# A change to a kernel

A Trainium2 kernel in raw Bass. Each change is traced through the code before it is run; then its result is given, and at the end why.

## The inputs

From the reference program:

~~~python
kernel_name = 'mk_adaln_ffn_d1_seqx_r4_045ed9'
_drawn_inputs = setup_inputs
def setup_inputs(seed: int=0):
    np.random.seed(seed)
    _w = jnp.asarray
    def _rec_inputs():
        import jax
        import jax.numpy as jnp
        _rk = jax.random.key(seed)
        x = -1.394e-06 + 0.9999 * jax.random.normal(jax.random.fold_in(_rk, 1), (64, 64, 512), jnp.float32)
        _lenS = 64 - jax.random.randint(jax.random.fold_in(_rk, 7), (64,), 0, max(1, 64 // 4) + 1, jnp.int32)
        _lenS2 = 64 - jax.random.randint(jax.random.fold_in(_rk, 8), (64,), 0, max(1, 64 // 4) + 1, jnp.int32)
        cond_2048 = -0.00499425 + 1.0058 * jax.random.normal(jax.random.fold_in(_rk, 11), (64, 512), jnp.float32)
        return (x, cond_2048)
    x, cond_2048 = _rec_inputs()
    def _L0_cond_setup():
        import jax, jax.numpy as jnp
        import numpy as np
        B, T, D = (16, 128, 512)
        key = jax.random.key(seed)
        k0, k1, k2, k3 = jax.random.split(key, 4)
        scale = 1.0 / np.sqrt(D)
        return {'initial_state': jax.random.normal(k0, (B, D), jnp.float32), 'inputs': jax.random.normal(k1, (B, T, D), jnp.float32), 'W_ih': jax.random.normal(k2, (D, 3 * D), jnp.float32) * scale, 'W_hh': jax.random.normal(k3, (D, 3 * D), jnp.float32) * scale, 'b_ih': jnp.zeros((3 * D,), jnp.float32), 'b_hh': jnp.zeros((3 * D,), jnp.float32)}
    _L0_cond_all = _L0_cond_setup()
    _L0_cond_in = {k: v for k, v in _L0_cond_all.items() if k in ('W_ih', 'W_hh', 'b_ih', 'b_hh')}
    del _L0_cond_all
    def _L0_ffn_setup():
        import jax, jax.numpy as jnp
        import numpy as np
        EPS = 1e-07
        def per_token_quant_int8(x, eps=EPS):
            absmax = jnp.max(jnp.abs(x), axis=-1, keepdims=True)
            scale = jnp.maximum(absmax, eps) / 127.0
            q = jnp.clip(jnp.round(x / scale), -128, 127).astype(jnp.int8)
            return (q, scale)
        key = jax.random.key(seed)
        k1, k2, k3, k4 = jax.random.split(key, 4)
        B, S, IN, OUT = (4, 1024, 512, 512)
        x = jax.random.normal(k1, (B, S, IN), dtype=jnp.float32)
        weight = jax.random.randint(k2, (OUT, IN), -127, 128, dtype=jnp.int32).astype(jnp.int8)
        w_scale = jax.random.uniform(k3, (OUT, 1), dtype=jnp.float32) * 0.01 + 0.0001
        bias = jax.random.normal(k4, (OUT,), dtype=jnp.float32)
        return {'x': x, 'weight': weight, 'w_scale': w_scale, 'bias': bias}
    _L0_ffn_all = _L0_ffn_setup()
    _L0_ffn_in = {k: v for k, v in _L0_ffn_all.items() if k in ('weight', 'w_scale', 'bias')}
    del _L0_ffn_all
    return {'x': x, 'cond_2048': cond_2048, 'L0_cond_W_ih': _L0_cond_in['W_ih'], 'L0_cond_W_hh': _L0_cond_in['W_hh'], 'L0_cond_b_ih': _L0_cond_in['b_ih'], 'L0_cond_b_hh': _L0_cond_in['b_hh'], 'L0_ffn_weight': _L0_ffn_in['weight'], 'L0_ffn_w_scale': _L0_ffn_in['w_scale'], 'L0_ffn_bias': _L0_ffn_in['bias']}
def setup_inputs(seed=0):
    import zlib
    import numpy as np
    out = dict(_drawn_inputs(seed))
    spreads = {'L0_cond_b_ih': (0.0, 0.1), 'L0_cond_b_hh': (0.0, 0.1)}
    factors = {}
    for name, (base, spread) in spreads.items():
        noise = np.random.default_rng([zlib.crc32(name.encode()), seed]).standard_normal(out[name].shape)
        drawn = base * np.exp(spread * noise) if base else spread * noise
        out[name] = jnp.asarray(drawn.astype(out[name].dtype))
    for name, factor in factors.items():
        out[name] = (out[name] * factor).astype(out[name].dtype)
    return out
~~~

## The kernel

This version passes the check below. Parts that the changes do not touch are left out, as marked.

~~~python
from contextlib import ExitStack
import concourse.bass as bass
from concourse import mybir
def gru_int8_kernel(nc, x_cols, x, cond, W_ih, W_hh, b_ih, b_hh, weight_t, w_scale, ffn_bias, out):
    F32, F32R = mybir.dt.float32, mybir.dt.float32r
    BF16, F16 = mybir.dt.bfloat16, mybir.dt.float16
    I8, I32 = mybir.dt.int8, mybir.dt.int32
    ALU, ACT = mybir.AluOpType, mybir.ActivationFunctionType
    AXIS_X = mybir.AxisListType.X
    B, T, D = x.shape
    P = 128
    K = D // P
    HALF = D // 2
    G = 3 * D
    RZ = 2 * HALF
    PAIRS = T // 2
    BODY = 4
    TRIPS = T // BODY
    FILL = 2
    RING = BODY
    N0 = 2 * RZ
    EPS, QMAX = 1e-7, 127.0
    MAGIC = 1.5 * 2.0 ** 23
    ctx = ExitStack()
    with ctx:
        def sb(name, shape, dt=F32):
            return ctx.enter_context(nc.sbuf_tensor(name, shape, dt))
        def bank(name):
            return ctx.enter_context(nc.psum_tensor(name, [P, 512], F32))
        def sem(name):
            return ctx.enter_context(nc.semaphore(name))
# ... lines 32 to 36 left out
        ffn_w = sb("ffn_w", [P, K, D], BF16)
# ... lines 38 to 40 left out
        warm = sb("warm", [P, 4 * P], BF16)
        wscale_row = sb("wscale_row", [P, D])
        fbias_row = sb("fbias_row", [P, D])
        ident = sb("ident", [P, P])
# ... lines 45 to 50 left out
        hT = sb("hT", [P, RING, K, B])
        rz = sb("rz", [P, RZ])
        omz = sb("omz", [P, HALF])
        zh = sb("zh", [P, HALF])
        absmax = sb("absmax", [P, 1])
        absmax_other = sb("absmax_other", [P, 1])
        scale = sb("scale", [P, 2, 1])
        inv = sb("inv", [P, 1])
        inv_wide = sb("inv_wide", [P, P])
        scaled = sb("scaled", [P, K, P])
        rounded = sb("rounded", [P, K, P])
        q = sb("q", [P, K, P], BF16)
        acc_scaled = sb("acc_scaled", [P, D])
# ... lines 64 to 71 stand in the diff
        def gi_bank(p, i):
            if isinstance(p, int) and p == 1 and i < 2:
                return (ps_ffn, ps_tok)[i]
            return ps_gi[i]
        gate = ps_n[:, HALF:]
        wih_loaded = [sem(f"wih_loaded{piece}") for piece in range(3 * K)]
        whh_rz_loaded = [sem(f"whh_rz_loaded{k}") for k in range(K)]
        whh_n_loaded = [sem(f"whh_n_loaded{k}") for k in range(K)]
        biases_loaded, h0_loaded = sem("biases_loaded"), sem("h0_loaded")
        ffn_consts_loaded, w8_loaded = sem("ffn_consts_loaded"), sem("w8_loaded")
        zeroed, ident_ready = sem("zeroed"), sem("ident_ready")
        warm_ready, x0_lo_ready = sem("warm_ready"), sem("x0_lo_ready")
# ... lines 84 to 87 left out
        gi_done = [sem(f"gi_done{i}") for i in range(3)]
        gi_used = [sem(f"gi_used{i}") for i in range(3)]
        rz_done, n_done = sem("rz_done"), sem("n_done")
        rz_pre_ready, rz_ready = sem("rz_pre_ready"), sem("rz_ready")
        hn_b_ready, r_hn_ready = sem("hn_b_ready"), sem("r_hn_ready")
        n_pre_ready, n_ready = sem("n_pre_ready"), sem("n_ready")
        omz_ready, zh_ready = sem("omz_ready"), sem("zh_ready")
        omz_n_ready, h_ready = sem("omz_n_ready"), sem("h_ready")
        hT_done, hT_ready = sem("hT_done"), sem("hT_ready")
        absmax_ready, absmax_other_ready = sem("absmax_ready"), sem("absmax_other_ready")
        scale_ready, inv_ready, inv_wide_ready = sem("scale_ready"), sem("inv_ready"), sem("inv_wide_ready")
# ... lines 99 to 106 stand in the diff
            if not (isinstance(count, int) and count <= 0):
# ... lines 108 to 123 stand in the diff
            if is_pair(p):
                eng.wait_ge(acc_scaled_ready, p + 1)
                wait(eng, y_ready, p)
                eng.tensor_tensor(ffn16[:], acc_scaled[:], fbias_row[:], ALU.add).then_inc(ffn16_ready, 1)
                eng.wait_ge(ffn16_ready, p + 1)
                eng.wait_ge(x_tok_loaded[s], 16 * (p - s) + 32)
                wait(eng, y_stored[s], 16 * (p - s))
                eng.tensor_tensor(y_tok[:, s], x_tok[:, s], ffn16[:], ALU.add).then_inc(y_ready, 1)
        block = ctx.enter_context(nc.Block())
        @block.sync
        def _(sp):
# ... lines 135 to 144 left out
            def load_x_tok(p, s):
                if is_pair(p):
                    wait(sp, y_ready, p - 1)
                    for t2 in range(2):
                        sp.dma_start(x_tok[t2 * B:(t2 + 1) * B, s], x_steps[bass.ds(2 * p + t2, 1)]
                                     ).then_inc(x_tok_loaded[s], 16)
            def store_y(p, s):
                if is_pair(p):
                    sp.wait_ge(y_ready, p + 1)
                    for t2 in range(2):
                        sp.dma_start(out_steps[bass.ds(2 * p + t2, 1)], y_tok[t2 * B:(t2 + 1) * B, s]
                                     ).then_inc(y_stored[s], 16)
            load_x(0, 0)
            for piece in range(1, 3 * K):
                k, cols = piece // 3, slice((piece % 3) * RZ, (piece % 3 + 1) * RZ)
# ... lines 160 to 165 left out
            for vec, tile in ((b_ih, bias_rzn), (b_hh, bias_hh)):
                gates = vec.rearrange("(a g h c) -> h a g c", a=1, g=3, h=2)
                for half in range(2):
                    sp.dma_start(tile[half * B:(half + 1) * B].rearrange("p (g c) -> p g c", g=3),
                                 gates[half].broadcast_to([B, 3, HALF])).then_inc(biases_loaded, 16)
            for j in range(2):
                for k in (j, 2 + j):
                    sp.dma_start(whh[:, k, 0:N0], W_hh[k * P:(k + 1) * P, 0:N0]).then_inc(whh_rz_loaded[k], 16)
            for j in range(2):
                for k in (j, 2 + j):
                    sp.dma_start(whh[:, k, N0:], W_hh[k * P:(k + 1) * P, N0:]).then_inc(whh_n_loaded[k], 16)
            load_x(2, 0)
            sp.dma_start(ffn_w8[:], weight_t.rearrange("(k p) n -> p k n", p=P)).then_inc(w8_loaded, 16)
            sp.dma_start(wscale_row[:], w_scale.rearrange("n a -> a n").broadcast_to([P, D])
                         ).then_inc(ffn_consts_loaded, 16)
# ... lines 181 to 186 stand in the diff
                        load_x(pair + 2, s)
# ... lines 188 to 203 stand in the diff
            pool.wait_ge(zeroed, 1)
            pool.affine_select(out=ident[:], in_=ident[:], compare_op=ALU.not_equal, fill=1.0, base=0,
                               pattern=[[-1, P]], channel_multiplier=1).then_inc(ident_ready, 1)
            def split_x_lo(p, s):
                if is_pair(p):
                    wait(pool, gi_done[2], p - 1)
                    pool.wait_ge(x_hi_ready, p + 1)
                    pool.tensor_tensor(x_lo[:, s], x_raw[:, s], x_hi[:, s].bitcast(F32), ALU.subtract
# ... lines 212 to 218 left out
            def body(trip):
                for s in range(BODY):
                    t = BODY * trip + s
                    pair, ps = 2 * trip + s // 2, s // 2
                    wait(pool, h_ready, t)
                    pool.wait_ge(rz_ready, t + 1)
                    pool.tensor_tensor(zh[:], rz[:, HALF:RZ], h[:, s % 2], ALU.mult).then_inc(zh_ready, 1)
                    pool.tensor_scalar(omz[:], rz[:, HALF:RZ], -1.0, 1.0, ALU.mult, ALU.add
                                       ).then_inc(omz_ready, 1)
                    if s % 2 == 0:
                        split_x_lo(pair + 2, ps)
# ... lines 230 to 236 stand in the diff
                if is_pair(p):
# ... lines 238 to 243 stand in the diff
                               ).then_inc(hT_ready, 1)
            act.dma_start(wih[:, 0, 0:RZ], W_ih[0:P, 0:RZ]).then_inc(wih_loaded[0], 16)
            split_x_hi(0, 0)
            for piece in range(3 * K):
                k, cols = piece // 3, slice((piece % 3) * RZ, (piece % 3 + 1) * RZ)
                act.wait_ge(wih_loaded[piece], 16)
                act.activation(wih_hi[:, k, cols], wih[:, k, cols], ACT.Copy).then_inc(wih_hi_ready, 1)
# ... lines 251 to 253 left out
            def body(trip):
                for s in range(BODY):
                    t = BODY * trip + s
                    pair = 2 * trip + s // 2
                    act.wait_ge(rz_pre_ready, t + 1)
# ... lines 259 to 269 stand in the diff
        @block.vector
        def _(dve):
            dve.memset(warm[:], 1.0).then_inc(warm_ready, 1)
            dve.memset(ones[:], 1.0)
            dve.wait_ge(x_hi_ready, 1)
            dve.tensor_tensor(x_lo[:, 0], x_raw[:, 0], x_hi[:, 0].bitcast(F32), ALU.subtract
                              ).then_inc(x0_lo_ready, 1)
            for piece in range(3 * K):
                k, cols = piece // 3, slice((piece % 3) * RZ, (piece % 3 + 1) * RZ)
                dve.wait_ge(wih_hi_ready, piece + 1)
                dve.tensor_tensor(wih_lo[:, k, cols], wih[:, k, cols], wih_hi[:, k, cols].bitcast(F32), ALU.subtract
                                  ).then_inc(wih_lo_ready, 1)
            dve.wait_ge(biases_ready, 1)
            def take_gi(p, ps, i):
                if not is_pair(p):
                    return
                dve.wait_ge(gi_done[i], p + 1)
                for t2 in range(2):
                    tok = slice(t2 * B, (t2 + 1) * B)
                    for half in ((i,) if i < 2 else (0, 1)):
                        rows = slice(half * B, (half + 1) * B)
                        cols = slice(0, RZ) if i < 2 else slice(RZ, 3 * HALF)
                        src = gi_bank(p, i)[tok, 0:RZ] if i < 2 else gi_bank(p, i)[tok, half * HALF:(half + 1) * HALF]
                        last = dve.tensor_tensor(gi[rows, ps, t2, cols], src, bias_rzn[rows, cols], ALU.add)
                last.then_inc(gi_used[i], 1)
            def row_max(u, buf, t2, ps):
                if not isinstance(u, int) or u >= 0:
                    own, other = slice(t2 * B, (t2 + 1) * B), slice((1 - t2) * B, (2 - t2) * B)
                    dve.wait_ge(h_ready, u + 1)
                    dve.tensor_reduce(absmax[:], h[:, buf], AXIS_X, ALU.max, apply_absolute_value=True
                                      ).then_inc(absmax_ready, 1)
                    dve.wait_ge(absmax_ready, u + 1)
                    dve.tensor_scalar(absmax_other[own], absmax[other], EPS, None, ALU.max
                                      ).then_inc(absmax_other_ready, 1)
                    dve.wait_ge(absmax_other_ready, u + 1)
                    dve.tensor_scalar(scale[own, ps], absmax[own], absmax_other[own], 1.0 / QMAX, ALU.max, ALU.mult
                                      ).then_inc(scale_ready, 1)
            def invert(p, ps, rows, u, nth):
                if is_pair(p):
                    dve.wait_ge(scale_ready, u + 1)
                    dve.reciprocal(inv[rows], scale[rows, ps]).then_inc(inv_ready, 1)
                    dve.wait_ge(inv_ready, nth + 1)
# ... lines 312 to 333 stand in the diff
                    dve.wait_ge(inv_cols_done, p + 1)
                    wait(dve, rounded_ready, p)
                    for t2 in range(2):
                        tok = slice(t2 * B, (t2 + 1) * B)
                        last = dve.tensor_tensor(scaled[:, :, tok], hT[:, slots[t2]],
                                                 ps_tok[:, tok].rearrange("p (a b) -> p a b", a=1
                                                                          ).broadcast_to([P, K, B]), ALU.mult)
                    last.then_inc(scaled_ready, 1)
                    dve.wait_ge(scaled_ready, p + 1)
                    dve.tensor_scalar(rounded[:], scaled[:], MAGIC, MAGIC + 127.0, ALU.add, ALU.min
                                      ).then_inc(rounded_ready, 1)
                    dve.wait_ge(rounded_ready, p + 1)
                    wait(dve, ffn_done, p)
                    dve.tensor_scalar(q[:], rounded[:], MAGIC - 128.0, MAGIC, ALU.max, ALU.subtract
                                      ).then_inc(q_ready, 1)
            def scale_acc(p, ps):
                if is_pair(p):
                    dve.wait_ge(ffn_done, p + 1)
                    wait(dve, ffn16_ready, p)
                    dve.scalar_tensor_tensor(acc_scaled[:], ps_ffn[:], scale[:, ps], wscale_row[:],
                                             ALU.mult, ALU.mult).then_inc(acc_scaled_ready, 1)
            for i in (2, 0, 1):
                take_gi(0, 0, i)
            def body(trip):
# ... lines 358 to 378 stand in the diff
                    dve.wait_ge(hn_b_ready, t + 1)
                    dve.wait_ge(rz_ready, t + 1)
                    dve.tensor_tensor(gate, gate, rz[:, 0:HALF], ALU.mult).then_inc(r_hn_ready, 1)
                    dve.wait_ge(r_hn_ready, t + 1)
                    dve.wait_ge(gi_used[2], pair + 1)
                    dve.tensor_tensor(gate, gate, gi[:, ps, t2, RZ:], ALU.add
# ... lines 385 to 392 stand in the diff
                    dve.wait_ge(omz_n_ready, t + 1)
                    dve.wait_ge(zh_ready, t + 1)
                    dve.tensor_tensor(h[:, (s + 1) % 2], gate, zh[:], ALU.add).then_inc(h_ready, 1)
                    if isinstance(t, int) and t == 0:
                        dve.wait_ge(w8_loaded, 16)
                        dve.tensor_copy(ffn_w[:].rearrange("p k n -> p (k n)"),
# ... lines 399 to 422 stand in the diff
            def gi_matmuls(p, ps, i, k_range):
                if not is_pair(p):
                    return
                if k_range[0] == 0:
                    if gi_bank(p, i) is ps_gi[i]:
                        wait(pe, gi_used[i], p)
                    pe.wait_ge(x_lo_ready, p)
                cols = slice(i * RZ, (i + 1) * RZ)
                for k in k_range:
                    for part, (xs, ws) in enumerate(PARTS):
                        last = pe.matmul(gi_bank(p, i)[:], xs[:, ps, k], ws[:, k, cols],
                                         start=(k == 0 and part == 0), stop=(k == K - 1 and part == 2))
                if k_range[-1] == K - 1:
                    last.then_inc(gi_done[i], 1)
            def transpose_h(t_next, buf):
                for j in range(2):
                    last = pe.transpose(ps_hT[:, j * P:(j + 1) * P], h[:, buf, j * P:(j + 1) * P], ident[:])
                last.then_inc(hT_done, 1)
            chunks = [(j, half, 2 * half + j) for j in range(2) for half in range(2)]
            def h_products(slot, first):
                for i, (j, kh, k) in enumerate(chunks):
                    if first:
                        pe.wait_ge(whh_rz_loaded[k], 16)
                    for half in range(2):
                        last = pe.matmul(ps_rz[half * B:(half + 1) * B, :], hT[:, slot, 2 * j + kh],
                                         whh[:, k, half * RZ:(half + 1) * RZ], start=(i == 0), stop=(i == K - 1))
                last.then_inc(rz_done, 1)
                for i, (j, kh, k) in enumerate(chunks):
                    if first:
                        pe.wait_ge(whh_n_loaded[k], 16)
                    for half in range(2):
                        last = pe.matmul(ps_n[half * B:(half + 1) * B, 0:HALF], hT[:, slot, 2 * j + kh],
                                         whh[:, k, N0 + half * HALF:N0 + (half + 1) * HALF],
                                         start=(i == 0), stop=(i == K - 1))
                last.then_inc(n_done, 1)
            def transpose_inv(p, nth, cols):
                if is_pair(p):
                    pe.wait_ge(inv_wide_ready, nth + 1)
                    pe.transpose(cols[:, 0:P], inv_wide[:], ident[:]).then_inc(inv_cols_done, 1)
            def ffn_products(p):
                if is_pair(p):
                    pe.wait_ge(q_ready, p + 1)
                    wait(pe, acc_scaled_ready, p)
# ... lines 466 to 471 stand in the diff
                last = pe.matmul(ps_gi[i][:], xs[:, 0, k], ws[:, k, i * RZ:(i + 1) * RZ],
                                 start=(k == 0 and part == 0), stop=(k == K - 1 and part == 2))
                if k == K - 1 and part == 2:
                    last.then_inc(gi_done[i], 1)
            pe.wait_ge(warm_ready, 1)
            for _ in range(WARM):
                pe.matmul(ps_ffn[:], warm[:, 0:P], warm[:], start=True, stop=True)
# ... lines 479 to 494 left out
            gi_matmuls(1, 1, 2, range(1))
            def body(trip):
                for s in range(BODY):
                    t = BODY * trip + s
                    pair, ps, t2 = 2 * trip + s // 2, s // 2, s % 2
                    pe.wait_ge(hT_ready, t + 1)
                    h_products(s, isinstance(t, int) and t == 0)
                    if isinstance(t, int) and t == 0:
                        gi_matmuls(1, 1, 2, range(1, K))
                        gi_matmuls(2, 0, 0, range(1))
# ... lines 505 to 540 stand in the diff
    import concourse.bacc as bacc
    from concourse.bass_utils import run_bass_kernel_spmd
    b, t, d = x.shape
    x_cols = np.ascontiguousarray(
        np.asarray(x).reshape(b, t // 2, 2, d // 128, 128).transpose(1, 4, 3, 2, 0)).reshape(t // 2, 128, -1)
    weight_t = np.ascontiguousarray(np.asarray(L0_ffn_weight).T).view(np.int32)
# ... lines 547 to 563 left out
~~~

## The check

Each version is built for the chip and then run in the instruction-level simulator with its race detector on. The run must end, and the outputs must be finite and agree with the reference within bounds. A version can fail by a data race, a semaphore race, a deadlock, NaN or inf, wrong values, a read of memory that it has not written, or a refusal by the build. The simulator fills memory that was never written with NaN and refuses most reads of bytes that still belong to an earlier tile.

## Change 1, to the kernel above

~~~diff
--- before.py
+++ after.py
@@ -64,8 +64,20 @@
         ffn16 = sb("ffn16", [P, D], F16)
         x_tok = sb("x_tok", [P, 2, D])
         y_tok = sb("y_tok", [P, 2, D])
-        tail_acc = sb("tail_acc", [P, D])
-        tail_ffn16 = sb("tail_ffn16", [P, D], F16)
+        wscale_half = sb("wscale_half", [P, HALF])
+        fbias_half = sb("fbias_half", [P, HALF])
+        tail_x = sb("tail_x", [P, 2, HALF])
+        tail_y = sb("tail_y", [P, 2, HALF])
+        tail_absmax = sb("tail_absmax", [P, 2, 1])
+        tail_other = sb("tail_other", [P, 2, 1])
+        tail_scale = sb("tail_scale", [P, 2, 1])
+        tail_inv = sb("tail_inv", [P, 2, 1])
+        tail_clipped = sb("tail_clipped", [P, HALF])
+        tail_rounded = sb("tail_rounded", [P, 2, HALF])
+        tail_qT = sb("tail_qT", [P, 2, 2, P], BF16)
+        tail_acc = sb("tail_acc", [P, HALF])
+        tail_scaled = sb("tail_scaled", [P, HALF])
+        tail_ffn16 = sb("tail_ffn16", [P, 2, HALF], F16)
         ps_rz, ps_n, ps_hT = bank("ps_rz"), bank("ps_n"), bank("ps_hT")
         ps_gi = [bank("ps_gi_rz0"), bank("ps_gi_rz1"), bank("ps_gi_n")]
         ps_tok, ps_ffn = bank("ps_tok"), bank("ps_ffn")
@@ -99,8 +111,16 @@
         inv_cols_done, scaled_ready = sem("inv_cols_done"), sem("scaled_ready")
         rounded_ready, q_ready, ffn_done = sem("rounded_ready"), sem("q_ready"), sem("ffn_done")
         acc_scaled_ready, ffn16_ready, y_ready = sem("acc_scaled_ready"), sem("ffn16_ready"), sem("y_ready")
-        tail_acc_ready, tail_ffn16_ready, tail_y_ready = sem("tail_acc_ready"), sem("tail_ffn16_ready"), sem("tail_y_ready")
-        tail_ffn_done = [sem("tail_ffn_done0"), sem("tail_ffn_done1")]
+        halves_loaded, tail_x_loaded = sem("halves_loaded"), sem("tail_x_loaded")
+        tail_absmax_ready, tail_other_ready = sem("tail_absmax_ready"), sem("tail_other_ready")
+        tail_scale_ready, tail_inv_ready = sem("tail_scale_ready"), sem("tail_inv_ready")
+        tail_clipped_ready, tail_rounded_ready = sem("tail_clipped_ready"), sem("tail_rounded_ready")
+        tail_qT_done, tail_qT_ready, tail_ffn_done = sem("tail_qT_done"), sem("tail_qT_ready"), sem("tail_ffn_done")
+        tail_acc_ready, tail_scaled_ready = sem("tail_acc_ready"), sem("tail_scaled_ready")
+        tail_x1_ready, last_acc_ready, last_ffn16_ready = sem("tail_x1_ready"), sem("last_acc_ready"), sem("last_ffn16_ready")
+        tail0_ffn16_ready, tail0_y_ready = sem("tail0_ffn16_ready"), sem("tail0_y_ready")
+        tail1_acc_ready, tail1_ffn16_ready, tail1_y_ready = sem("tail1_acc_ready"), sem("tail1_ffn16_ready"), sem("tail1_y_ready")
+        last_y_ready, tail_stored = sem("last_y_ready"), sem("tail_stored")
         x_tok_loaded = [sem("x_tok_loaded0"), sem("x_tok_loaded1")]
         y_stored = [sem("y_stored0"), sem("y_stored1")]
         def wait(eng, semaphore, count):
@@ -108,16 +128,18 @@
                 eng.wait_ge(semaphore, count)
         LAST = PAIRS - 1
         WARM = 9
-        def is_last(trip):
-            return isinstance(trip, int) and trip == TRIPS - 1
+        def is_step(t, which):
+            return isinstance(t, int) and t == which
+        HEADS = [slice(0, B), slice(B, P)]
         def is_pair(p):
             return not isinstance(p, int) or 0 <= p < PAIRS
         def steps(eng, body):
             for trip in range(FILL):
                 body(trip)
-            with eng.Fori(FILL, TRIPS - 1) as trip:
+            with eng.Fori(FILL, TRIPS - 2) as trip:
                 body(trip)
-            body(TRIPS - 1)
+            for trip in range(TRIPS - 2, TRIPS):
+                body(trip)
         x_steps = x.rearrange("b t d -> t b d")
         out_steps = out.rearrange("b t d -> t b d")
         def finish_y(eng, p, s):
@@ -181,6 +203,16 @@
             sp.dma_start(fbias_row[:], ffn_bias.rearrange("(a n) -> a n", a=1).broadcast_to([P, D])
                          ).then_inc(ffn_consts_loaded, 16)
             def body(trip):
+                if isinstance(trip, int) and trip == 1:
+                    for half, rows in enumerate(HEADS):
+                        cols = slice(half * HALF, (half + 1) * HALF)
+                        sp.dma_start(wscale_half[rows], w_scale[cols].rearrange("n a -> a n").broadcast_to([B, HALF])
+                                     ).then_inc(halves_loaded, 16)
+                        sp.dma_start(fbias_half[rows], ffn_bias[cols].rearrange("(a n) -> a n", a=1
+                                                                                ).broadcast_to([B, HALF])
+                                     ).then_inc(halves_loaded, 16)
+                        for i in range(2):
+                            sp.dma_start(tail_x[rows, i], x_steps[T - 2 + i, :, cols]).then_inc(tail_x_loaded, 16)
                 for s in range(2):
                     pair = 2 * trip + s
                     if not (isinstance(trip, int) and pair == 0):
@@ -188,16 +220,16 @@
                     load_x_tok(pair - 1, 1 - s)
                     store_y(pair - 2, s)
             steps(sp, body)
-            load_x_tok(LAST, 1)
-            store_y(LAST - 1, 0)
-            for side in range(2):
-                cols = slice(side * HALF, (side + 1) * HALF)
-                sp.wait_ge(tail_y_ready, side + 1)
-                for t2 in range(2):
-                    sp.dma_start(out_steps[T - 2 + t2, :, cols], y_tok[t2 * B:(t2 + 1) * B, 1, cols]
-                                 ).then_inc(y_stored[1], 16)
-            sp.wait_ge(y_stored[0], 32 * (PAIRS // 2))
-            sp.wait_ge(y_stored[1], 32 * (PAIRS // 2) + 32)
+            for i, semaphore in enumerate((tail0_y_ready, tail1_y_ready)):
+                sp.wait_ge(semaphore, 1)
+                for half in ((0, 1) if i == 0 else (0,)):
+                    sp.dma_start(out_steps[T - 2 + i, :, half * HALF:(half + 1) * HALF], tail_y[HEADS[half], i]
+                                 ).then_inc(tail_stored, 16)
+            sp.wait_ge(last_y_ready, 1)
+            sp.dma_start(out_steps[T - 4], y_tok[0:B, 0]).then_inc(tail_stored, 16)
+            sp.wait_ge(y_stored[0], 32 * (PAIRS // 2 - 1))
+            sp.wait_ge(y_stored[1], 32 * (PAIRS // 2 - 1))
+            sp.wait_ge(tail_stored, 16 * 6)
         @block.gpsimd
         def _(pool):
             pool.memset(ident[:], 0.0).then_inc(zeroed, 1)
@@ -230,7 +262,18 @@
                     else:
                         finish_y(pool, pair - 2, ps)
             steps(pool, body)
-            finish_y(pool, LAST - 1, 0)
+            pool.wait_ge(halves_loaded, 64)
+            pool.wait_ge(tail_x_loaded, 64)
+            pool.wait_ge(tail_acc_ready, 1)
+            pool.tensor_tensor(tail_scaled[:], tail_acc[:], wscale_half[:], ALU.mult).then_inc(tail_scaled_ready, 1)
+            pool.wait_ge(tail_scaled_ready, 1)
+            pool.tensor_tensor(tail_ffn16[:, 0], tail_scaled[:], fbias_half[:], ALU.add).then_inc(tail0_ffn16_ready, 1)
+            pool.wait_ge(tail0_ffn16_ready, 1)
+            pool.tensor_tensor(tail_y[:, 0], tail_x[:, 0], tail_ffn16[:, 0], ALU.add).then_inc(tail0_y_ready, 1)
+            pool.wait_ge(last_ffn16_ready, 1)
+            pool.wait_ge(x_tok_loaded[0], 16 * (LAST - 1) + 32)
+            pool.wait_ge(y_stored[0], 16 * (LAST - 1))
+            pool.tensor_tensor(y_tok[:, 0], x_tok[:, 0], ffn16[:], ALU.add).then_inc(last_y_ready, 1)
         @block.scalar
         def _(act):
             def split_x_hi(p, s):
@@ -238,6 +281,10 @@
                     wait(act, gi_done[2], p - 1)
                     act.wait_ge(x_loaded[s], 8 * (p - s) + 16)
                     act.activation(x_hi[:, s], x_raw[:, s], ACT.Copy).then_inc(x_hi_ready, 1)
+            def copy_qT(i, bank_):
+                act.wait_ge(tail_qT_done, i + 1)
+                act.activation(tail_qT[:, i].rearrange("p j n -> p (j n)"), bank_[:, 0:HALF], ACT.Copy, bias=-MAGIC
+                               ).then_inc(tail_qT_ready, 1)
             def copy_hT(t_next, slot):
                 act.wait_ge(hT_done, t_next + 1)
                 act.activation(hT[:, slot].rearrange("p k b -> p (k b)"), ps_hT[:, 0:2 * P], ACT.Copy
@@ -259,11 +306,27 @@
                     act.activation(rz[:], ps_rz[:], ACT.Sigmoid).then_inc(rz_ready, 1)
                     if isinstance(t, int) and t == 0:
                         split_x_hi(2, 0)
+                    if is_step(t, T - 1):
+                        copy_qT(0, ps_gi[1])
                     act.wait_ge(n_pre_ready, t + 1)
                     act.activation(gate, gate, ACT.Tanh).then_inc(n_ready, 1)
+                    if is_step(t, T - 1):
+                        act.wait_ge(tail_ffn_done, 1)
+                        act.activation(tail_acc[:], ps_gi[2][:, 0:HALF], ACT.Copy, scale=tail_scale[:, 0]
+                                       ).then_inc(tail_acc_ready, 1)
+                        copy_qT(1, ps_hT)
+                        act.wait_ge(tail1_y_ready, 1)
+                        act.dma_start(out_steps[T - 1, :, HALF:], tail_y[HEADS[1], 1]).then_inc(tail_stored, 16)
+                        act.wait_ge(last_y_ready, 1)
+                        act.dma_start(out_steps[T - 3], y_tok[B:P, 0]).then_inc(tail_stored, 16)
+                        continue
                     if s % 2 == 0:
                         wait(act, scaled_ready, pair - 1)
                     copy_hT(t + 1, (s + 1) % RING)
+                    if is_step(t, T - 2):
+                        act.wait_ge(tail_x_loaded, 64)
+                        act.wait_ge(inv_cols_done, LAST)
+                        act.activation(ps_tok[:, HALF:], tail_x[:, 1], ACT.Copy).then_inc(tail_x1_ready, 1)
                     if s % 2 == 0 and not (isinstance(t, int) and t == 0):
                         split_x_hi(pair + 2, s // 2)
             steps(act, body)
@@ -312,22 +375,29 @@
                     wait(dve, inv_cols_done, nth)
                     dve.tensor_scalar(inv_wide[rows], ones[rows], inv[rows], None, ALU.mult
                                       ).then_inc(inv_wide_ready, 1)
-            def quantize_last(t2, nth, cols, slot):
-                tok = slice(t2 * B, (t2 + 1) * B)
-                dve.wait_ge(inv_cols_done, nth + 1)
-                if t2 == 1:
-                    dve.wait_ge(hT_ready, T + 1)
-                dve.wait_ge(rounded_ready, nth)
-                dve.tensor_tensor(scaled[:, :, tok], hT[:, slot],
-                                  cols[:, tok].rearrange("p (a b) -> p a b", a=1).broadcast_to([P, K, B]), ALU.mult
-                                  ).then_inc(scaled_ready, 1)
-                dve.wait_ge(scaled_ready, nth + 1)
-                dve.tensor_scalar(rounded[:, :, tok], scaled[:, :, tok], MAGIC, MAGIC + 127.0, ALU.add, ALU.min
-                                  ).then_inc(rounded_ready, 1)
-                dve.wait_ge(rounded_ready, nth + 1)
-                dve.wait_ge(ffn_done, LAST)
-                dve.tensor_scalar(q[:, :, tok], rounded[:, :, tok], MAGIC - 128.0, MAGIC, ALU.max, ALU.subtract
-                                  ).then_inc(q_ready, 1)
+            def tail_step(i):
+                buf = (T - 1 + i) % 2
+                dve.wait_ge(h_ready, T - 1 + i)
+                dve.tensor_reduce(tail_absmax[:, i], h[:, buf], AXIS_X, ALU.max, apply_absolute_value=True
+                                  ).then_inc(tail_absmax_ready, 1)
+                dve.wait_ge(tail_absmax_ready, i + 1)
+                for own in range(2):
+                    dve.tensor_scalar(tail_other[HEADS[own], i], tail_absmax[HEADS[1 - own], i], EPS, None, ALU.max
+                                      ).then_inc(tail_other_ready, 1)
+                dve.wait_ge(tail_other_ready, 2 * i + 2)
+                dve.tensor_scalar(tail_scale[:, i], tail_absmax[:, i], tail_other[:, i], 1.0 / QMAX, ALU.max, ALU.mult
+                                  ).then_inc(tail_scale_ready, 1)
+                dve.wait_ge(tail_scale_ready, i + 1)
+                dve.reciprocal(tail_inv[:, i], tail_scale[:, i]).then_inc(tail_inv_ready, 1)
+                dve.wait_ge(tail_inv_ready, i + 1)
+                clipped = tail_clipped[:] if i == 0 else ps_rz[:, HALF:]
+                if i == 1:
+                    dve.wait_ge(rz_ready, T)
+                dve.tensor_scalar(clipped, h[:, buf], tail_inv[:, i], 127.0, ALU.mult, ALU.min
+                                  ).then_inc(tail_clipped_ready, 1)
+                dve.wait_ge(tail_clipped_ready, i + 1)
+                dve.tensor_scalar(tail_rounded[:, i], clipped, -128.0, MAGIC, ALU.max, ALU.add
+                                  ).then_inc(tail_rounded_ready, 1)
             def quantize(p, ps):
                 if is_pair(p):
                     slots = (1, 2) if ps == 0 else (3, 0)
@@ -358,21 +428,37 @@
                 for s in range(BODY):
                     t = BODY * trip + s
                     pair, ps, t2 = 2 * trip + s // 2, s // 2, s % 2
-                    if t2 == 0:
+                    if is_step(t, T - 5):
+                        take_gi(LAST - 1, 0, 1)
+                        scale_acc(LAST - 4, 1)
+                    elif is_step(t, T - 4):
+                        take_gi(LAST - 1, 0, 2)
+                        quantize(LAST - 3, 0)
+                    elif is_step(t, T - 3):
+                        take_gi(LAST, 1, 0)
+                        scale_acc(LAST - 3, 0)
+                    elif is_step(t, T - 2):
+                        take_gi(LAST, 1, 1)
+                        take_gi(LAST, 1, 2)
+                        quantize(LAST - 2, 1)
+                    elif is_step(t, T - 1):
+                        quantize(LAST - 1, 0)
+                        scale_acc(LAST - 2, 1)
+                        tail_step(0)
+                    elif t2 == 0:
                         take_gi(pair + 1, 1 - ps, 0)
                         quantize(pair - 2, ps)
                     else:
                         take_gi(pair + 1, 1 - ps, 1)
                         take_gi(pair + 1, 1 - ps, 2)
                         scale_acc(pair - 2, ps)
-                        if is_last(trip) and s == BODY - 1:
-                            quantize(LAST - 1, 0)
                     dve.wait_ge(rz_done, t + 1)
                     dve.wait_ge(gi_used[0], pair + 1)
                     dve.wait_ge(gi_used[1], pair + 1)
                     dve.tensor_tensor(ps_rz[:], ps_rz[:], gi[:, ps, t2, 0:RZ], ALU.add
                                       ).then_inc(rz_pre_ready, 1)
-                    row_max(t - 1, s % 2, 1 - t2, 1 - ps if t2 == 0 else ps)
+                    if not is_step(t, T - 1):
+                        row_max(t - 1, s % 2, 1 - t2, 1 - ps if t2 == 0 else ps)
                     dve.wait_ge(n_done, t + 1)
                     dve.tensor_tensor(gate, ps_n[:, 0:HALF], bias_hn[:], ALU.add
                                       ).then_inc(hn_b_ready, 1)
@@ -385,8 +471,6 @@
                                       ).then_inc(n_pre_ready, 1)
                     if t2 == 0:
                         invert(pair - 1, 1 - ps, slice(0, P), t - 1, pair - 1)
-                    elif is_last(trip) and s == BODY - 1:
-                        invert(LAST, 1, slice(0, B), T - 2, LAST)
                     dve.wait_ge(n_ready, t + 1)
                     dve.wait_ge(omz_ready, t + 1)
                     dve.tensor_tensor(gate, gate, omz[:], ALU.mult).then_inc(omz_n_ready, 1)
@@ -399,24 +483,22 @@
                                         ffn_w8[:].rearrange("p k n -> p (k n)").bitcast(I8)).then_inc(ffn_w_ready, 1)
                         dve.wait_ge(ffn_consts_loaded, 32)
             steps(dve, body)
-            row_max(T - 1, 0, 1, 1)
-            invert(LAST, 1, slice(B, P), T - 1, LAST + 1)
-            quantize_last(0, LAST, ps_tok, 3)
-            quantize_last(1, LAST + 1, ps_gi[0], 0)
-            scale_acc(LAST - 1, 0)
-            dve.wait_ge(x_tok_loaded[1], 16 * (LAST - 1) + 32)
-            dve.wait_ge(y_stored[1], 16 * (LAST - 1))
-            for side, acc in enumerate((ps_rz, ps_n)):
-                cols = slice(side * HALF, (side + 1) * HALF)
-                dve.wait_ge(tail_ffn_done[side], 1)
-                dve.scalar_tensor_tensor(tail_acc[:, cols], acc[:, 0:HALF], scale[:, 1], wscale_row[:, cols],
-                                         ALU.mult, ALU.mult).then_inc(tail_acc_ready, 1)
-                dve.wait_ge(tail_acc_ready, side + 1)
-                dve.tensor_tensor(tail_ffn16[:, cols], tail_acc[:, cols], fbias_row[:, cols], ALU.add
-                                  ).then_inc(tail_ffn16_ready, 1)
-                dve.wait_ge(tail_ffn16_ready, side + 1)
-                dve.tensor_tensor(y_tok[:, 1, cols], x_tok[:, 1, cols], tail_ffn16[:, cols], ALU.add
-                                  ).then_inc(tail_y_ready, 1)
+            tail_step(1)
+            dve.wait_ge(ffn_done, LAST)
+            dve.wait_ge(y_ready, LAST - 1)
+            dve.scalar_tensor_tensor(ps_ffn[:], ps_ffn[:], scale[:, 0], wscale_row[:], ALU.mult, ALU.mult
+                                     ).then_inc(last_acc_ready, 1)
+            dve.wait_ge(last_acc_ready, 1)
+            dve.tensor_tensor(ffn16[:], ps_ffn[:], fbias_row[:], ALU.add).then_inc(last_ffn16_ready, 1)
+            dve.wait_ge(halves_loaded, 64)
+            dve.wait_ge(tail_ffn_done, 2)
+            dve.scalar_tensor_tensor(ps_rz[:, 0:HALF], ps_rz[:, 0:HALF], tail_scale[:, 1], wscale_half[:],
+                                     ALU.mult, ALU.mult).then_inc(tail1_acc_ready, 1)
+            dve.wait_ge(tail1_acc_ready, 1)
+            dve.tensor_tensor(tail_ffn16[:, 1], ps_rz[:, 0:HALF], fbias_half[:], ALU.add).then_inc(tail1_ffn16_ready, 1)
+            dve.wait_ge(tail1_ffn16_ready, 1)
+            dve.wait_ge(tail_x1_ready, 1)
+            dve.tensor_tensor(tail_y[:, 1], ps_tok[:, HALF:], tail_ffn16[:, 1], ALU.add).then_inc(tail1_y_ready, 1)
         @block.tensor
         def _(pe):
             PARTS = ((x_hi, wih_hi), (x_lo, wih_hi), (x_hi, wih_lo))
@@ -466,6 +548,67 @@
                     for i, (j, kh, k) in enumerate(chunks):
                         last = pe.matmul(ps_ffn[:], q[:, 2 * j + kh], ffn_w[:, k], start=(i == 0), stop=(i == K - 1))
                     last.then_inc(ffn_done, 1)
+            def keep_clock(n):
+                for _ in range(n):
+                    pe.matmul(ps_gi[0][:], warm[:, 0:P], warm[:], start=True, stop=True)
+            def transpose_tail_q(i, bank_):
+                pe.wait_ge(tail_rounded_ready, i + 1)
+                for j in range(2):
+                    last = pe.transpose(bank_[:, j * P:(j + 1) * P], tail_rounded[:, i, j * P:(j + 1) * P], ident[:])
+                last.then_inc(tail_qT_done, 1)
+            def tail_products(i, bank_):
+                pe.wait_ge(tail_qT_ready, i + 1)
+                for n, (j, kh, k) in enumerate(chunks):
+                    for half in range(2):
+                        last = pe.matmul(bank_[half * B:(half + 1) * B, 0:HALF], tail_qT[:, i, j, kh * B:(kh + 1) * B],
+                                         ffn_w[:, k, half * HALF:(half + 1) * HALF], start=(n == 0), stop=(n == K - 1))
+                last.then_inc(tail_ffn_done, 1)
+            def late_fill(t):
+                if t == T - 7:
+                    transpose_inv(LAST - 4, LAST - 4, ps_tok)
+                    gi_matmuls(LAST - 1, 0, 0, range(K))
+                elif t == T - 6:
+                    gi_matmuls(LAST - 1, 0, 1, range(1, K))
+                    ffn_products(LAST - 4)
+                    gi_matmuls(LAST - 1, 0, 2, range(1))
+                elif t == T - 5:
+                    transpose_inv(LAST - 3, LAST - 3, ps_tok)
+                    gi_matmuls(LAST - 1, 0, 2, range(2, K))
+                    gi_matmuls(LAST, 1, 0, range(2))
+                elif t == T - 4:
+                    gi_matmuls(LAST, 1, 0, range(3, K))
+                    ffn_products(LAST - 3)
+                    gi_matmuls(LAST, 1, 1, range(2))
+                elif t == T - 3:
+                    transpose_inv(LAST - 2, LAST - 2, ps_tok)
+                    gi_matmuls(LAST, 1, 1, range(3, K))
+                    gi_matmuls(LAST, 1, 2, range(K - 1))
+                elif t == T - 2:
+                    ffn_products(LAST - 2)
+                    pe.wait_ge(gi_used[0], PAIRS)
+                    keep_clock(4)
+                    transpose_inv(LAST - 1, LAST - 1, ps_tok)
+                    keep_clock(2)
+                else:
+                    pe.wait_ge(gi_used[1], PAIRS)
+                    transpose_tail_q(0, ps_gi[1])
+                    ffn_products(LAST - 1)
+                    pe.wait_ge(gi_used[2], PAIRS)
+                    tail_products(0, ps_gi[2])
+                    keep_clock(4)
+            def later_fill(t):
+                if t == T - 7:
+                    gi_matmuls(LAST - 1, 0, 1, range(1))
+                elif t == T - 6:
+                    gi_matmuls(LAST - 1, 0, 2, range(1, 2))
+                elif t == T - 5:
+                    gi_matmuls(LAST, 1, 0, range(2, 3))
+                elif t == T - 4:
+                    gi_matmuls(LAST, 1, 1, range(2, 3))
+                elif t == T - 3:
+                    gi_matmuls(LAST, 1, 2, range(K - 1, K))
+                else:
+                    keep_clock(3)
             def first_gi(piece, part):
                 k, i = piece // 3, piece % 3
                 xs, ws = PARTS[part]
@@ -505,36 +648,35 @@
                     elif isinstance(t, int) and t == 1:
                         gi_matmuls(2, 0, 0, range(2, K))
                         gi_matmuls(2, 0, 1, range(K - 2))
+                    elif isinstance(t, int) and t > T - 8:
+                        late_fill(t)
                     elif t2 == 0:
                         gi_matmuls(pair + 1, 1 - ps, 1, range(K - 1, K))
                         ffn_products(pair - 2)
                         gi_matmuls(pair + 1, 1 - ps, 2, range(K - 1))
-                        if is_last(trip) and s == BODY - 2:
-                            transpose_inv(LAST - 1, LAST - 1, ps_tok)
                     else:
-                        if is_last(trip) and s == BODY - 1:
-                            ffn_products(LAST - 1)
-                            transpose_inv(LAST, LAST, ps_tok)
-                        else:
-                            transpose_inv(pair - 1, pair - 1, ps_tok)
+                        transpose_inv(pair - 1, pair - 1, ps_tok)
                         gi_matmuls(pair + 2, ps, 0, range(K))
                         gi_matmuls(pair + 2, ps, 1, range(K - 2))
+                    if is_step(t, T - 1):
+                        continue
                     pe.wait_ge(h_ready, t + 1)
                     transpose_h(t + 1, (s + 1) % 2)
                     if isinstance(t, int) and t == 0:
                         gi_matmuls(2, 0, 0, range(1, 2))
+                    elif isinstance(t, int) and t > T - 8:
+                        later_fill(t)
                     elif t2 == 0:
                         gi_matmuls(pair + 1, 1 - ps, 2, range(K - 1, K))
                     else:
                         gi_matmuls(pair + 2, ps, 1, range(K - 2, K - 1))
             steps(pe, body)
-            transpose_inv(LAST, LAST + 1, ps_gi[0])
-            pe.wait_ge(q_ready, LAST + 2)
-            for side, acc in enumerate((ps_rz, ps_n)):
-                for i, (j, kh, k) in enumerate(chunks):
-                    last = pe.matmul(acc[:, 0:HALF], q[:, 2 * j + kh], ffn_w[:, k, side * HALF:(side + 1) * HALF],
-                                     start=(i == 0), stop=(i == K - 1))
-                last.then_inc(tail_ffn_done[side], 1)
+            keep_clock(12)
+            pe.wait_ge(hT_ready, T)
+            transpose_tail_q(1, ps_hT)
+            keep_clock(3)
+            pe.wait_ge(tail_rounded_ready, 2)
+            tail_products(1, ps_rz)
 def kernel(x, cond_2048, L0_cond_W_ih, L0_cond_W_hh, L0_cond_b_ih, L0_cond_b_hh,
            L0_ffn_weight, L0_ffn_w_scale, L0_ffn_bias):
     import numpy as np
~~~

### Trace

1. Hunks in order:
- Buffers: `tail_acc` and `tail_ffn16` are reshaped. New are `wscale_half`, `fbias_half`, `tail_x`, `tail_y`, statistics, `tail_clipped`, `tail_rounded`, `tail_qT`, `tail_scaled`.
- Semaphores: tail set replaced, `halves_loaded` to `tail_stored`.
- Helpers: `is_step`, `HEADS`; `Fori(FILL, TRIPS - 2)`, then trips 14 and 15 in Python.
- SP: eight loads in trip 1; new final stores.
- Pool: half of the tail arithmetic, plus pair 30.
- ACT: `copy_qT`, scaled `tail_acc`, `ps_tok[:, HALF:]` written at T-2, two stores, `continue` at T-1.
- DVE: `tail_step` replaces `quantize_last`; fills for T-5 to T-1; new end.
- PE: `late_fill`, `later_fill`, `keep_clock`, tail transposes and products.

2. Constants: B=64, T=64, P=128, HALF=256, K=4, PAIRS=32, LAST=31, TRIPS=16. The dynamic trips are 2 to 13; t=56 to 63 are Python integers. `late_fill` takes t=57 to 63. The buffers grow by roughly 10 KiB per partition; the visible tensors, with the three wih copies and whh at about 96 KiB, sum to around 165 KiB, far below 208.

3. PE input products. At t=55 and 56 the ordinary branch completes pair 29. Then pair 30: bank 0 at 57; bank 1 chunk 0 at 57 late, 1-3 at 58; bank 2 chunk 0 at 58, 1 late, 2-3 at 59. Pair 31: bank 0 chunks 0,1 / 2 / 3 over 59-60; bank 1 chunks 0,1 / 2 / 3 over 60-61; bank 2 chunks 0-2 then 3 at 61. Every chunk occurs once and each final chunk increments `gi_done[i]`.

4. Does DVE take them in time? t=58 takes (30,0), t=59 (30,1), t=60 (30,2), t=61 (31,0), t=62 (31,1) and (31,2). At t=60, `gi_used[2]` must reach 31, and the take at the top of that step supplies it. Slot 0 of `gi` was last read at t=57, before its first rewrite at 58. `x_lo_ready >= 31` for pair 31 comes from Pool at t=58, whose `wait(pool, gi_done[2], p - 1)` needs 30, met by PE at 56. No cycle.

5. FFN sequence: quantize 27, 28, 29, 30 at t=58, 60, 62, 63; scale_acc 27, 28, 29 at 59, 61, 63. Products 27 to 30 run at 58, 60, 62, 63. `ffn_products(30)` needs `q_ready >= 31` and `acc_scaled_ready >= 30`, both supplied by DVE at t=63. Quantize 30 reads hT slots 1 and 2, states 61 and 62. PE waited `hT_ready >= 63` before `transpose_inv(30)`, so `inv_cols_done >= 31` covers slot 2. `copy_hT(63)` overwrites slot 3 only after `scaled_ready >= 30`. These orders hold.

6. Can t=62 or 63 deadlock? At 62 PE waits for `inv_wide_ready >= 31`; DVE's invert(30) needs `scale_ready >= 62` from `row_max(61)` in that step, and h_products(62) was issued first. At 63 DVE runs quantize, scale_acc and `tail_step(0)` before releasing the sigmoid; none waits on that sigmoid. PE's `tail_qT_ready >= 1` follows `copy_qT(0, ps_gi[1])` after that sigmoid. ACT's `tail_ffn_done >= 1` follows. It closes.

7. Tail values. `tail_step(0)` uses buffer 63 % 2 = 1, written at step 62; `tail_step(1)` uses buffer 0 after `h_ready >= 64`. `tail_other` swaps the 64-row heads, then max and 1/127 give the token scale. Clipping at integers 127 and -128 before rounding gives what rounding first gives. `bias=-MAGIC` restores small integers, exact in BF16. The transpose columns are (kh, b), so `tail_qT[:, i, j, kh * B:...]` pairs with k = 2*kh + j in `ffn_w`. Both halves start groups in different quadrants, so neither clears the other's bits.

8. Bank reuse: `keep_clock` on `ps_gi[0]` follows `gi_used[0] >= 32`; `ps_gi[1]` and `ps_gi[2]` follow the same count. `ps_hT` is free after `hT_ready >= 64`. `ps_rz[:, HALF:]` is written after `rz_ready >= T`, and PE returns to that bank after `tail_rounded_ready >= 2`. These are guarded per bank.

9. `ps_tok` remains. ACT at t=62 runs
`act.wait_ge(inv_cols_done, LAST)`
`act.activation(ps_tok[:, HALF:], tail_x[:, 1], ACT.Copy)`.
The value 31 means that PE finished `transpose_inv(30)` into `ps_tok[:, 0:P]`. Who reads that transpose? DVE's `quantize(LAST - 1, 0)` at t=63, with `dve.wait_ge(inv_cols_done, p + 1)`, also 31, then two `tensor_tensor` instructions reading `ps_tok[:, tok]`. Both engines leave on the same PE event.

10. Is there another edge? ACT first waits `scaled_ready >= 30`, which is quantize 29, and `hT_done >= 64` in `copy_hT(63)`. The latter follows `h_ready >= 63`, the last DVE instruction of step 62. DVE then goes straight to quantize 30. Its `rounded_ready >= 30` is already met by quantize 29, and no ACT semaphore stands before the reads. `tail_x1_ready` is awaited by DVE only near the end. So ACT's write of columns 256-511 and DVE's read of columns 0-127 are unordered, in the same bank and all four quadrants.

11. The bytes are disjoint. The Trainium skill's PSUM page nevertheless counts a ScalarE access against a VectorE access of one bank and quadrant as a collision even at disjoint columns, and asks for a semaphore guard by bank. By rough costs, ACT must pass two transposes and a 256-column copy first, so the accesses may just miss each other; that is timing, not an order.

12. Final stores. `y_ready` reaches 30, `y_stored` 480 on both slots (15 pairs of 32), and `x_tok_loaded[0]` 512 = 16*30+32. Six stores give `tail_stored` 96. `ffn16` is rewritten after `y_ready >= 30`. `tail_x` and the half constants each wait for 64, the full sum of four DMAs. Tokens 60, 61, 62 and 63 are all covered.

13. Weighing: counts, layout and arithmetic close, and no deadlock appears. The one open place is `ps_tok` at the t=62/63 boundary, a bank conflict on possible schedules. The forecast is a data race by PSUM bank conflict. The doubt is whether the disjoint columns and the likely spacing keep it unreported.

Verdict before the run: it fails with a data race (chance of passing: 45 in 100).

### Result

The version failed with a data race.

~~~text
PsumBankConflict: PSUM bank conflict (core 0): Activation WRITE(ps_tok) and the earlier DVE READ(ps_tok) both use PSUM bank 6, partitions 0-31, and nothing orders them: the earlier instruction is DVE instruction #1049 and engine Activation is only synchronized with DVE instructions through #1047.
Prior Instruction I-1439 : DVE TensorTensor out=[dt.float32@scaled_set+64:[[512, 128], [128, 4], [1, 64]]] in=[dt.float32@hT_set+512:[[1024, 128], [1, 256]], dt.float32@ps_tok_set+64:[[512, 128], [0, 4], [1, 64]]] op=AluOpType.mult  update:S[scaled_ready]++1
Current Instruction I-664 : ACT Activation wait:S[inv_cols_done]>=31 out=[dt.float32@ps_tok_set+256:[[512, 128], [1, 256]]] in=[dt.float32@tail_x_set+256:[[512, 128], [1, 256]], 0, 1, 0] func=ActivationFunctionType.Copy  update:S[tail_x1_ready]++1
~~~

## Trying a fix

Steps 9 and 10 found this fault. I-664 is ACT's copy into `ps_tok[:, HALF:]`, waiting only for `inv_cols_done` 31; I-1439, DVE #1049, is the second read of `quantize(30)`, while ACT knows DVE through #1047. ACT must wait for `scaled_ready` 31, that quantize's own increment.

~~~diff
--- before.py
+++ after.py
@@ -327,4 +327,5 @@
                         act.wait_ge(tail_x_loaded, 64)
                         act.wait_ge(inv_cols_done, LAST)
+                        act.wait_ge(scaled_ready, LAST)
                         act.activation(ps_tok[:, HALF:], tail_x[:, 1], ACT.Copy).then_inc(tail_x1_ready, 1)
                     if s % 2 == 0 and not (isinstance(t, int) and t == 0):
~~~

`quantize(p)` raises `scaled_ready` to p + 1, so 31 marks both `ps_tok` reads of pair 30. The new risk is a cycle: ACT now waits for DVE's step 63 before its own. Those reads need only the copies up to `copy_hT(63)`, already issued, and PE's transpose of step 62, so none appears. The later reader of the copy waits for `tail_x1_ready`. A second bank conflict hidden behind this one is the remaining doubt. Chance of passing: 87 in 100.

The patched version passed the check.

The pass confirms that `scaled_ready` 31 orders the copy and that no deadlock follows; the patched version was not run on a chip. It cures the fault and gives up the copy's overlap with those reads. The kept `inv_cols_done` wait is now implied.

"waiting only for" is false: `act.wait_ge(tail_x_loaded, 64)` precedes the copy. "must" is too strong: `rounded_ready` 31 also follows the reads. "need only the copies up to `copy_hT(63)`" is inexact: the reads use slots 1 and 2, so they need the copies up to `copy_hT(62)`, and in DVE's order they also follow step 62, with its ACT sigmoid and tanh and its Pool products. All of these come before the new wait or do not depend on it, so there is still no cycle.

## Why change 1 failed

The PSUM page of the Trainium skill decides the case: two engines must be ordered per bank and quadrant, whichever columns they touch. Before the change no printed ACT line used `ps_tok`, so waits between PE and DVE guarded it.

A chip has nothing to order them either. If the two overlap, the same page gives `PSUM_COLLISION`, status 1004, and mostly wrong data in the reader. Whether they overlap in time on a chip was not measured.

The trace in hindsight. The forecast before the run was right, and steps 9 and 10 decided it. The message shows ACT's wait on 31 and its last edge from DVE; DVE's wait is read from the code.

One figure is unsupported, the SBUF total in step 2. The growth is 13 KiB new less 3 KiB old, so 10 KiB, but the printed allocations with the 96 KiB come to about 143 KiB, not about 165 KiB. The rest likely lies in left-out allocations.

Recounted and holding in step 12: six stores give 96, `y_stored` reaches 480 and `x_tok_loaded[0]` 512. The four half-constant DMAs give 64, and `scaled_ready >= 30` in step 10 is quantize 29.

The doubt in step 13, whether disjoint columns would go unreported, is settled: the checker reports them. The patched version's pass bears out the closed counts and waits in the simulator only.

To carry over. When a change parks data in unused columns of a live PSUM bank, list every other engine's access to that bank, reads and writes, in the quadrants touched. For each one find a chain of waits that puts it wholly before or wholly after the new access; here that is a wait on the last reader's completion. A wait on the producer that also releases the reader orders nothing between the two.
